# A change to a kernel

A Trainium2 kernel in raw Bass. Each change is traced through the code before it is run; then its result is given, and at the end why.

## The inputs

The reference program's inputs, by name, type and shape:

~~~text
x: float32 [16, 128, 256]
fside_S2_0: float32 [128]
ctx_2048: float32 [16, 128, 256]
g_xattn: float32 [2]
g_ffn: float32 [2]
L0_xattn_k: float32 [16, 256]
L0_ffn_Wr: float32 [256, 8]
L0_ffn_Wg: float32 [8, 256, 176]
L0_ffn_Wu: float32 [8, 256, 176]
L0_ffn_Wd: float32 [8, 176, 256]
L0_ffn_Sg: float32 [256, 704]
L0_ffn_Su: float32 [256, 704]
L0_ffn_Sd: float32 [704, 256]
L0_ffn_Wsg: float32 [256, 1]
L1_ffn_gate_w: float32 [8, 256]
L1_ffn_w_up: float32 [704, 256]
L1_ffn_w_gate: float32 [704, 256]
L1_ffn_w_down: float32 [256, 704]
L1_ffn_up_A: float32 [8, 16, 256]
L1_ffn_up_B: float32 [8, 704, 16]
L1_ffn_gate_A: float32 [8, 16, 256]
L1_ffn_gate_B: float32 [8, 704, 16]
L1_ffn_down_A: float32 [8, 16, 704]
L1_ffn_down_B: float32 [8, 256, 16]
~~~

## The kernel

This version passes the check below. Parts that the changes do not touch are left out, as marked.

~~~python
from contextlib import ExitStack
import concourse.bass as bass
from concourse import mybir
F32 = mybir.dt.float32
F32R = mybir.dt.float32r
BF16 = mybir.dt.bfloat16
I32 = mybir.dt.int32
ALU = mybir.AluOpType
ACT = mybir.ActivationFunctionType
AX_X = mybir.AxisListType.X
P = 128
B = 16
D = 256
DT = D // P
G = 4
BG = B // G
# ... lines 17 to 19 left out
E = 8
RANK = 16
F0, FS = 176, 704
EJ = E * F0 // P
# ... lines 24 to 30 left out
W1K = 8
W1C = W1N // W1K
NR = E + 2
# ... lines 34 to 46 left out
PHASES = 4
class Count:
    def __init__(self, sem):
        self.sem, self.base, self.n = sem, 0, 0
    def mark(self, ins):
        ins.then_inc(self.sem, 1)
# ... lines 53 to 60 left out
def flamingo_kernel(nc, x, ctx_nat, ctx_half, ctx_t, ctx_one, filt, bias, gates, w0, wr, w1, gw, ramp_in, out):
    es = ExitStack()
    with es:
        sb = lambda name, shape, dt=F32: es.enter_context(nc.sbuf_tensor(name, shape, dt))
        sem = lambda name: es.enter_context(nc.semaphore(name))
        bank = [es.enter_context(nc.psum_tensor(f"bank{i}", [P, 1024], F32)) for i in range(4)]
        X = sb("X", [P, B, D])
        ident = sb("ident", [P, P])
# ... lines 69 to 74 left out
        ramp = sb("ramp", [P, E])
        wr_sb = sb("wr_sb", [P, DT, NR])
        gw_sb = sb("gw_sb", [P, DT, E])
# ... lines 78 to 104 left out
        yb = [bank[0][:, 0:512], bank[0][:, 512:1024]]
        TV, WB, OB = bank[1], bank[2], bank[3]
# ... lines 107 to 110 left out
        xH = R1[:, r_at:r_at + DT * NT].rearrange("p (k t) -> p k t", k=DT)
        xL = R1[:, r_at + 2 * NT:r_at + 4 * NT].rearrange("p (k t) -> p k t", k=DT)
# ... lines 113 to 117 left out
        xT = xT.rearrange("p (k t) -> p k t", k=DT)
        b_silu, b_scaled = (A1[:, i * 2 * NT:(i + 1) * 2 * NT].rearrange("p (u t) -> p u t", u=2) for i in range(2))
        b_h, b_comb = (A1[:, i * 2 * NT:(i + 1) * 2 * NT].rearrange("p (u t) -> p u t", u=2) for i in (2, 3))
        G_, U_ = [bank[0][:, 0:512], bank[1][:, 0:512]], [bank[0][:, 512:1024], bank[1][:, 512:1024]]
        TP, DN = bank[2], bank[3]
        (lg, es_, eq, rk, oh1, oh2, l2) = carve(small, [BG * NR, BG * (E + 1), BG * E, BG * E, BG * E, BG * E, BG * E])
# ... lines 124 to 128 left out
        qT = A1[:, 4096:5120].rearrange("p (b k t) -> p b k t", b=BG, k=DT)
        qn = A1[:, 5120:6144].rearrange("p (b d) -> p b d", b=BG)
        kbd_ = A1[:, 7168:15360]
        kbd = kbd_.rearrange("p (r b k h t) -> p r b k h t", r=2, b=2, k=DT, h=HH)
# ... lines 133 to 138 left out
        S_, PTP, O_, OT, TQ = bank[0:2], bank[2], bank[3][:, 0:HEADS * OS], bank[3][:, 512:768], bank[3][:, 768:1024]
        w1H, w1L = R1[:, 0:W1N], R1[:, W1N:2 * W1N]
        (dsilu_, dcb_, dxT_, dM2_, dscaled_, dc1_, dc2_, dw_) = carve(
            A1, [2 * NT, G * 2 * NT, G * DT * NT, G * NT, 2 * NT, 2 * NT, 2 * NT, 3 * NT])
        dxT = dxT_.rearrange("p (g k t) -> p g k t", g=G, k=DT)
        dcb = dcb_.rearrange("p (g r t) -> p g r t", g=G, r=2)
# ... lines 145 to 149 left out
        dhot = d_tmp.bitcast(BF16).rearrange("p (r b t) -> p r b t", r=2, b=B)
        dsilu, dscaled, dc1, dc2 = (v.rearrange("p (u t) -> p u t", u=2) for v in (dsilu_, dscaled_, dc1_, dc2_))
        (dst_, dmv_, dvar, dtmp, drs, dnb) = carve(dM2_, [B * 6, B * 2, B, B, B, B])
        (dlg_, deq_, dl2_, do1_, do2_, drk, dtop, dctok, cT_) = carve(
            A1[:, 31 * NT:], [B * E, B * E, B * E, B * E, B * E, B, 2 * B, 2 * B, P])
        dstat = dst_.rearrange("p (b s) -> p b s", b=B)
        dmv = dmv_.rearrange("p (b s) -> p b s", b=B)
        dlg, deq, dl2, do1, do2 = (v.rearrange("p (b e) -> p b e", b=B) for v in (dlg_, deq_, dl2_, do1_, do2_))
        cT = cT_[0:2 * B, :]
# ... lines 159 to 167 left out
        mneg, mtop, msum, mrcp = (small[0:2 * B, 300 + i:301 + i] for i in range(4))
# ... lines 169 to 178 left out
        consts_ready = sem("consts_ready")
        x0_loaded, xrest_loaded = sem("x0_loaded"), sem("xrest_loaded")
        gates_loaded, small_loaded, toep_loaded = sem("gates_loaded"), sem("small_loaded"), [sem("toep_loaded0"), sem("toep_loaded1")]
        ctxN_loaded = sem("ctxN_loaded")
        ctxT_loaded = [sem("ctxT_loaded0"), sem("ctxT_loaded1")]
        stg_loaded = [sem("stg_loaded0"), sem("stg_loaded1")]
        wH_ready, wL_ready = sem("wH_ready"), sem("wL_ready")
        gate_ready = sem("gate_ready")
        dve_step = sem("dve_step")
        ve_ready, sd_ready, ln_ready, vN_ready = sem("ve_ready"), sem("sd_ready"), sem("ln_ready"), sem("vN_ready")
        vtp_ready, vT_ready, bvx_ready, w_ready, t_done = (
            sem("vtp_ready"), sem("vT_ready"), sem("bvx_ready"), sem("w_ready"), sem("t_done"))
        kv_ready, y_ready, z_ready, z4_ready, o_ready, a_done = (
            sem("kv_ready"), sem("y_ready"), sem("z_ready"), sem("z4_ready"), sem("o_ready"), sem("a_done"))
        xturned, xT_ready, xH_ready, xL_ready = sem("xturned"), sem("xT_ready"), sem("xH_ready"), sem("xL_ready")
        logits_ready, expin_ready, exp_ready, spread_ready, spread_turned, comb_ready = (
            sem("logits_ready"), sem("expin_ready"), sem("exp_ready"), sem("spread_ready"), sem("spread_turned"),
            sem("comb_ready"))
        gu_ready, silu_ready, scaled_ready, h_ready, hH_ready, hL_ready, down_done, b_done = (
            sem("gu_ready"), sem("silu_ready"), sem("scaled_ready"), sem("h_ready"), sem("hH_ready"), sem("hL_ready"),
            sem("down_done"), sem("b_done"))
        kbd_zeroed, qT_turned, qT_ready = sem("kbd_zeroed"), sem("qT_turned"), sem("qT_ready")
        kbd_loaded = [sem("kbd_loaded0"), sem("kbd_loaded1")]
        va_loaded = [sem("va_loaded0"), sem("va_loaded1")]
        stg1_loaded = [sem("stg1_loaded0"), sem("stg1_loaded1")]
        w1H_ready, w1L_ready = sem("w1H_ready"), sem("w1L_ready")
        ot_zeroed, ot_taken, o_turned = sem("ot_zeroed"), sem("ot_taken"), sem("o_turned")
        scores_ready, shifted, exp_done, p_turned, pT_ready, pv_done, o_read, c_done = (
            sem("scores_ready"), sem("shifted"), sem("exp_done"), sem("p_turned"), sem("pT_ready"), sem("pv_done"),
            sem("o_read"), sem("c_done"))
        d_logits, tops_ready, tops_turned, topmax_ready, cexp_ready, c_ready, c_back, ctok_ready = (
            sem("d_logits"), sem("tops_ready"), sem("tops_turned"), sem("topmax_ready"), sem("cexp_ready"),
# ... lines 211 to 217 stand in the diff
        cH_ready, cL_ready, sH_ready, sL_ready, ddown_done = (
            sem("cH_ready"), sem("cL_ready"), sem("sH_ready"), sem("sL_ready"), sem("ddown_done"))
        w_mixed, w_sum, wsH_ready, wsL_ready, dn_ready, d_done = (
            sem("w_mixed"), sem("w_sum"), sem("wsH_ready"), sem("wsL_ready"), sem("dn_ready"), sem("d_done"))
        out_stored = sem("out_stored")
        block = es.enter_context(nc.Block())
        SPLIT_AT = (2, 6, 10, 14)
        CH = len(SPLIT_AT)
        @block.sync
        def _(sp):
            sp.dma_start(X[:, 0:BG, :], x[0:BG].rearrange("b p d -> p b d")).then_inc(x0_loaded, 16)
            sp.dma_start(gate_in[:], gates.partition_broadcast(P)).then_inc(gates_loaded, 16)
            sp.dma_start(bias_c[:], bias.rearrange("(p a) -> p a", a=1)).then_inc(gates_loaded, 16)
            for s in range(2):
                sp.dma_start(ctxT[:, s], ctx_half[0, s]).then_inc(ctxT_loaded[s], 16)
            sp.dma_start(toep[:, 0:TOEP_H], filt[:, 0:TOEP_H]).then_inc(toep_loaded[0], 16)
            sp.dma_start(ctxN, ctx_nat[0:BG].rearrange("b p d -> p b d")).then_inc(ctxN_loaded, 16)
            sp.dma_start(toep[:, TOEP_H:], filt[:, TOEP_H:]).then_inc(toep_loaded[1], 16)
            sp.dma_start(X[:, BG:B, :], x[BG:B].rearrange("b p d -> p b d")).then_inc(xrest_loaded, 16)
            sp.dma_start(ramp[:], ramp_in.partition_broadcast(P)).then_inc(small_loaded, 16)
            sp.dma_start(wr_sb[:], wr.rearrange("p (k n) -> p k n", k=DT)).then_inc(small_loaded, 16)
            sp.dma_start(gw_sb[:], gw.rearrange("p (k n) -> p k n", k=DT)).then_inc(small_loaded, 16)
# ... lines 240 to 263 left out
            if PHASES == 2:
                sp.wait_ge(b_done, 1 + 2 * G)
            def keys(g, r):
                src = ctx_t[bass.ds(g, 1)].rearrange("a p (k b) t -> (a p) b k t", k=DT)
# ... lines 268 to 274 left out
            def weights1(g, r):
                if not isinstance(g, int) or g > 0:
                    sp.wait_ge(w1L_ready, 2 * g + r - 1)
                sp.dma_start(stg1[r], w1[bass.ds(2 * g + r, 1)].rearrange("a p n -> (a p) n")
                             ).then_inc(stg1_loaded[r], 16)
            if PHASES > 2:
# ... lines 281 to 294 left out
                sp.wait_ge(c_done, B)
            if PHASES > 3:
# ... lines 297 to 305 left out
        def _(pool):
# ... lines 307 to 310 left out
            c.mark(nc.gpsimd.memset(ident[:], 0.0))
# ... lines 312 to 314 left out
            c.mark(nc.gpsimd.affine_select(out=ident[:], in_=ident[:], compare_op=ALU.not_equal, fill=1.0, base=0,
# ... lines 316 to 323 left out
            c.mark(nc.gpsimd.tensor_copy(identb[:], ident[:]))
# ... lines 325 to 346 left out
            if PHASES > 2:
# ... lines 348 to 350 left out
            def split_low1(g, r):
# ... lines 352 to 354 left out
                nc.gpsimd.tensor_tensor(w1L[:, dst], stg1[r], w1H[:, dst].bitcast(F32), ALU.subtract
                                        ).then_inc(w1L_ready, 1)
            if PHASES > 2:
# ... lines 358 to 360 left out
            if PHASES > 3:
# ... lines 362 to 364 left out
                pool.wait_ge(dM_ready, 2 * G)
# ... lines 366 to 370 left out
        def _(act):
            act.wait_ge(gates_loaded, 32)
            nc.scalar.activation(gate[:], gate_in[:], ACT.Tanh).then_inc(gate_ready, 1)
            def normed(g, dst, phase=0):
                act.wait_ge(ln_ready, G * phase + g + 1)
                for b in range(BG):
                    nc.scalar.activation(dst[:, b:b + 1, :], X[:, bass.ds(g * BG + b, 1), :], ACT.Identity,
                                         bias=nb[:, b:b + 1], scale=rs[:, b:b + 1]).then_inc(vN_ready, 1)
# ... lines 379 to 382 left out
            def a_turned(g, first=False):
# ... lines 384 to 386 left out
                for k in range(DT):
                    nc.scalar.activation(vT[:, k * BG:(k + 1) * BG, :], TV[:, k * NT:(k + 1) * NT], ACT.Copy
                                         ).then_inc(vT_ready, 1)
            def split_high(g, c):
                n = g * CH + c
                act.wait_ge(stg_loaded[c % 2], (g * (CH // 2) + c // 2 + 1) * 16)
                nc.scalar.activation(w0H[:, bass.ds(n, 1), :], stg[:, c % 2:c % 2 + 1, :], ACT.Copy).then_inc(wH_ready, 1)
# ... lines 394 to 400 left out
            def norm_one(g, b, dst, phase):
                if b == 0:
                    act.wait_ge(ln_ready, G * phase + g + 1)
                nc.scalar.activation(dst[:, b:b + 1, :], X[:, bass.ds(g * BG + b, 1), :], ACT.Identity,
                                     bias=nb[:, b:b + 1], scale=rs[:, b:b + 1]).then_inc(vN_ready, 1)
# ... lines 406 to 412 left out
            def b_turned(g):
                act.wait_ge(xturned, g + 1)
                if not (isinstance(g, int) and g == 0):
                    act.wait_ge(xL_ready, 2 * g)
                nc.scalar.activation(xT, TP[:].rearrange("p (k t) -> p k t", k=DT), ACT.Copy).then_inc(xT_ready, 1)
            def b_exp(g):
                act.wait_ge(expin_ready, g + 1)
                nc.scalar.activation(es_, es_, ACT.Exp).then_inc(exp_ready, 1)
            def b_high_x(g):
                act.wait_ge(xT_ready, g + 1)
                for k in range(DT):
                    nc.scalar.activation(xH[:, k], xT[:, k], ACT.Copy).then_inc(xH_ready, 1)
            def b_take_comb(g):
                act.wait_ge(spread_turned, g + 1)
                nc.scalar.activation(b_comb, TP[:].rearrange("p (r t) -> p r t", r=2), ACT.Copy).then_inc(comb_ready, 1)
# ... lines 428 to 433 left out
            def b_high(g, j):
# ... lines 435 to 440 left out
                nc.scalar.activation(hH[0:pr, j % 2], b_h[0:pr, j % 2], ACT.Copy).then_inc(hH_ready, 1)
            def b_tiles(g, more):
                for j in range(1, J0):
# ... lines 444 to 454 left out
                    if not more and 10 <= j < 14 and PHASES > 2:
# ... lines 456 to 462 left out
            if PHASES > 1:
                for b in range(BG):
                    b_norm(0, b)
            for c in range(J0 - CH * (G - 1)):
                split_high(G - 1, c)
                if PHASES > 1 and c == 1:
                    b_turned(0)
                if PHASES > 1 and c == 3:
                    b_exp(0)
            if PHASES > 1:
# ... lines 473 to 479 left out
            def c_high(g, r):
                n = 2 * g + r
                act.wait_ge(stg1_loaded[r], 16 * (g + 1))
                nc.scalar.activation(w1H[:, bass.ds(n * W1C, W1C)], stg1[r], ACT.Copy).then_inc(w1H_ready, 1)
            def c_exp(g, k):
                n = 8 * g + k
                act.wait_ge(shifted, n + 1)
                nc.scalar.activation(E_[:, k % 2], E_[:, k % 2], ACT.Exp).then_inc(exp_done, 1)
            def c_evac(g, k):
# ... lines 489 to 494 left out
                nc.scalar.activation(PT_[:, k % 2], PTP[:].rearrange("p (h k) -> p h k", h=HH), ACT.Copy
                                     ).then_inc(pT_ready, 1)
            def c_take_q(g, b):
                act.wait_ge(qT_turned, BG * g + b + 1)
                act.wait_ge(scores_ready, 8 * (g - 1) + 2 * b + 2)
                nc.scalar.activation(qT[:, b], TQ.rearrange("p (k t) -> p k t", k=DT), ACT.Copy).then_inc(qT_ready, 1)
            def c_take_ot(g, k):
                act.wait_ge(pv_done, 1 + 8 * g + k + 1)
                nc.scalar.activation(ot_, OT, ACT.Copy).then_inc(ot_taken, 1)
            def d_norm(g):
                if g == 0:
                    act.wait_ge(scores_ready, 8 * G)
                act.wait_ge(ln_ready, 3 * G + (1 if g < G - 1 else 2))
                if g >= 2:
                    act.wait_ge(xturned, G + g - 1)
                for b in range(BG):
                    t = g * BG + b
                    nc.scalar.activation(dxn[:, g % 2, b], X[:, t], ACT.Identity, bias=dnb[:, t:t + 1],
                                         scale=drs[:, t:t + 1]).then_inc(vN_ready, 1)
            def c_steps(g, more):
                for k in range(8):
                    if more and k in TURN_AT:
                        c_take_q(g + 1, TURN_AT.index(k))
                    if k < 7 or more:
                        c_evac(g + (k + 1) // 8, (k + 1) % 8)
                    c_take_ot(g, k)
                    if k < 6 or more:
                        c_exp(g + (k + 2) // 8, (k + 2) % 8)
                    if more and k in (3, 4):
                        if k == 3:
                            act.wait_ge(qT_turned, BG * (g + 1))
                        for b in ((0, 1), (2, 3))[k - 3]:
# ... lines 527 to 534 stand in the diff
                for b in range(BG):
                    nc.scalar.activation(qT[:, b], bank[2][:, b * D:(b + 1) * D].rearrange("p (k t) -> p k t", k=DT),
                                         ACT.Copy).then_inc(qT_ready, 1)
                c_exp(0, 0)
                c_exp(0, 1)
                c_evac(0, 0)
                c_first = True
                with act.Fori(0, G - 1) as g:
# ... lines 543 to 560 stand in the diff
                    nc.scalar.activation(dst[:, g], bank[g % 2][:, r * 512:(r + 1) * 512], ACT.Copy
                                         ).then_inc(dM_ready, 1)
            def d_high_x(g):
                for k in range(DT):
                    nc.scalar.activation(xH[:, k], dxT[:, bass.ds(g, 1), k], ACT.Copy).then_inc(xH_ready, 1)
            def d_high_z(g):
                for n, r in enumerate(Z_ORDER):
                    act.wait_ge(zm_ready, 4 * g + n + 1)
                    nc.scalar.activation(dzH[:, r], dz[r], ACT.Copy).then_inc(zH_ready, 1)
            def d_silu(g, j, k, first=False):
                i = at_ev[j, k]
                pr = TAIL if j == SJ - 1 else P
                act.wait_ge(ev_ready, NE * g + i + 1)
                if not first:
                    act.wait_ge(ch_ready, 1 + NE * g + i - 1)
                nc.scalar.activation(dsilu[0:pr, i % 2], U_[j % 2][0:pr], ACT.Silu).then_inc(dsilu_ready, 1)
            def d_high_first(g, j, first=False):
                pr = TAIL if j == SJ - 1 else P
                act.wait_ge(ch_ready, 1 + NE * g + at_ev[j, 0] + 1)
                if not first:
                    act.wait_ge(ddown_done, 1 + SJ * g + j - 1)
                nc.scalar.activation(dcH[0:pr, j % 2], dc1[0:pr, j % 2], ACT.Copy).then_inc(cH_ready, 1)
            def d_high_sum(g, j):
                pr = TAIL if j == SJ - 1 else P
                act.wait_ge(sum_ready, SJ * g + j + 1)
                nc.scalar.activation(dsH[0:pr, j % 2], dc2[0:pr, j % 2], ACT.Copy).then_inc(sH_ready, 1)
# ... lines 587 to 589 left out
            def d_tiles(g, more):
                for j in range(1, SJ):
                    d_silu(g, j, 0)
                    d_silu(g, j - 1, 1)
                    if more and j == SJ - 1:
                        act.wait_ge(ev_ready, NE * g + at_ev[SJ - 1, 0] + 1)
                        d_high_x(g + 1)
# ... lines 597 to 604 left out
                nc.scalar.activation(dwH, dw[:, 2], ACT.Copy).then_inc(wsH_ready, 1)
                if more:
                    d_first(g + 1)
            if PHASES > 3:
# ... lines 609 to 614 left out
        def _(dve):
            step = Count(dve_step)
            def link(ins):
                step.mark(ins)
                dve.wait_ge(dve_step, step.value())
# ... lines 620 to 626 left out
            def run_all(chain):
                take(chain, len(chain))
            def take(chain, n):
                for op in chain[:n]:
                    op()
                del chain[:n]
# ... lines 633 to 684 left out
            def a_skip(g):
                dve.wait_ge(w_ready, g + 1)
                Xg = X[:, bass.ds(g * BG, BG), :]
                link(nc.vector.tensor_tensor(vN, WB[:].rearrange("p (b d) -> p b d", b=BG), ctxN, ALU.mult))
# ... lines 689 to 700 left out
            def a_heads(g, more):
                route = route_chain(0) if PHASES > 1 and not more else []
                for h in range(LEAD, NH0 + LEAD if more else NH0):
# ... lines 704 to 708 left out
                    take(beside, 2)
# ... lines 710 to 718 left out
                    take(beside, 2)
# ... lines 720 to 723 left out
                    if h == NH0 + 1:
                        if not isinstance(g, int):
                            a_stats(g + 2, gate[:, 0:1], g)
                        elif PHASES > 1:
                            a_stats(0, None, g)
                run_all(route)
            def top2_chain(lg, eq, rk, l2, m1, m2, dst1, dst2):
                n = lg.shape[1]
                order = ramp[:].unsqueeze(1).to_broadcast([P, n, E])
                def first_max(src, mx, dst):
                    wide = lambda v: v.unsqueeze(2).to_broadcast([P, n, E])
                    return [
                        chained(lambda: nc.vector.tensor_reduce(mx, src, AX_X, ALU.max)),
                        chained(lambda: nc.vector.tensor_tensor(eq, src, wide(mx), ALU.is_equal)),
                        chained(lambda: nc.vector.tensor_tensor(eq, eq, order, ALU.mult)),
                        chained(lambda: nc.vector.tensor_reduce(rk, eq, AX_X, ALU.max)),
# ... lines 740 to 743 left out
            def route_chain(g):
                tops = top2_chain(lg[:, :, 0:E], eq, rk[:, :, 0], l2, m1, m2, oh1, oh2)
# ... lines 746 to 748 left out
                def shared():
                    dve.wait_ge(dve_step, step.value())
                    nc.vector.tensor_scalar(es_[:, :, E], lg[:, :, E], -1.0, None, ALU.mult).then_inc(expin_ready, 1)
                def total():
                    dve.wait_ge(exp_ready, g + 1)
                    step.mark(nc.vector.tensor_reduce(den[:, 0:BG], es_[:, :, 0:E], AX_X, ALU.add))
# ... lines 755 to 757 left out
                return [logits] + tops[:5] + [
                    free(lambda: nc.vector.tensor_tensor(es_[:, :, 0:E], lg[:, :, 0:E],
                                                         m1.unsqueeze(2).to_broadcast([P, BG, E]), ALU.subtract)),
# ... lines 761 to 763 left out
                    chained(lambda: nc.vector.tensor_scalar(den[:, BG:], es_[:, :, E], 1.0, None, ALU.add)),
                    chained(lambda: nc.vector.reciprocal(rcp, den)),
                    chained(lambda: nc.vector.tensor_tensor(oh1, oh1, es_[:, :, 0:E], ALU.mult)),
                    chained(lambda: nc.vector.tensor_tensor(oh1, oh1, rcp[:, 0:BG].unsqueeze(2).to_broadcast([P, BG, E]),
                                                            ALU.mult)),
                    chained(lambda: nc.vector.tensor_copy(spread[:, 0].rearrange("p b (e r) -> p b e r", e=E),
                                                          oh1.unsqueeze(3).to_broadcast([P, BG, E, RANK]))),
                    spread_gate]
            N_ROUTE = 1 + 11 + 1 + 1 + 1 + 1 + 1 + 1 + 1 + 1
            def b_low_x(g):
                for k in range(DT):
# ... lines 775 to 777 left out
            def b_hidden(g, j, beside=()):
# ... lines 779 to 784 left out
                if beside:
                    take(beside, 2)
# ... lines 787 to 795 left out
            def b_tiles(g, more):
                if more:
                    norm, route = stats_chain(g + 1, None), route_chain(g + 1)
                else:
                    norm, route = stats_chain(0, HD ** -0.5) if PHASES > 2 else [], []
                for j in range(1, J0):
                    beside = norm or (route if j > 11 else [])
                    b_hidden(g, j, beside)
                    take(beside, 1)
# ... lines 805 to 808 left out
                    take(beside, 2)
# ... lines 810 to 819 left out
            def c_shift(g, k, beside=()):
# ... lines 821 to 824 left out
                step.mark(nc.vector.tensor_reduce(mx[:, u], S, AX_X, ALU.max))
                found = step.value()
                if beside:
                    take(beside, 2)
# ... lines 829 to 831 left out
                if beside:
                    take(beside, 2)
                dve.wait_ge(dve_step, found)
                if not (isinstance(n, int) and n < 2):
                    dve.wait_ge(p_turned, n - 1)
                nc.vector.scalar_tensor_tensor(out=E_[:, u], in0=S, scalar=MASKED,
                                               in1=mx[:, u].unsqueeze(2).to_broadcast([P, HH, P]),
                                               op0=ALU.max, op1=ALU.subtract).then_inc(shifted, 1)
            def c_finish(g, b):
                t = BG * g + b
                dve.wait_ge(o_turned, 2 * t + 2)
                O = O_.rearrange("p (h e) -> p h e", h=HEADS)
                link(nc.vector.reciprocal(r16, O[:, :, HD]))
                nc.vector.scalar_tensor_tensor(out=otmp, in0=O[:, :, 0:HD], scalar=gate[:, 1:2],
                                               in1=r16.unsqueeze(2).to_broadcast([P, HEADS, HD]),
                                               op0=ALU.mult, op1=ALU.mult).then_inc(o_read, 1)
                dve.wait_ge(o_read, 1 + t + 1)
                Xt = X[:, bass.ds(t, 1), :]
                nc.vector.tensor_tensor(Xt, Xt, otmp.rearrange("p h e -> p (h e)").unsqueeze(1), ALU.add
                                        ).then_inc(c_done, 1)
            def d_shift(lo, hi):
# ... lines 853 to 858 stand in the diff
                    dve.wait_ge(c_done, B - BG)
                for k in range(8):
                    if k < 6 or more:
# ... lines 862 to 871 stand in the diff
            def d_take_x(g):
                dve.wait_ge(xturned, G + g + 1)
# ... lines 874 to 890 stand in the diff
                nc.vector.memset(scrap[:], 0.0).then_inc(tops_ready, 1)
                run_all(tops[7:])
                dve.wait_ge(dve_step, step.value())
                for r, hot in enumerate((do1, do2)):
                    ins = nc.vector.tensor_scalar(dhot[:, r].rearrange("p b (e r) -> p b e r", e=E),
                                                  hot.unsqueeze(3).to_broadcast([P, B, E, RANK]), LORA_ALPHA, None,
                                                  ALU.mult)
# ... lines 898 to 916 stand in the diff
                    nc.vector.tensor_tensor(xL[:, k], dxT[:, bass.ds(g, 1), k], xH[:, k].bitcast(F32), ALU.subtract
                                            ).then_inc(xL_ready, 1)
            def d_split_z(g):
                dve.wait_ge(dMD_ready, g + 1)
                for n, r in enumerate(Z_ORDER):
                    dve.wait_ge(z_psum, 2 * g + n % 2 + 1)
                    m = (dM1[:, bass.ds(g, 1)] if r % 2 == 0 else dMD).bitcast(F32)
                    nc.vector.tensor_tensor(dz[r], (U_, G_)[r // 2][0], m, ALU.mult).then_inc(zm_ready, 1)
                for n, r in enumerate(Z_ORDER):
                    dve.wait_ge(zH_ready, 4 * g + n + 1)
                    nc.vector.tensor_tensor(dzL[:, r], dz[r], dzH[:, r].bitcast(F32), ALU.subtract
                                            ).then_inc(zL_ready, 1)
            def d_rows(g, j, k):
                i = at_ev[j, k]
                pr = TAIL if j == SJ - 1 else P
                dst = (dc1, dc2)[k]
                dve.wait_ge(ev_ready, NE * g + i + 1)
                nc.vector.tensor_tensor(dscaled[0:pr, i % 2], G_[j % 2][0:pr], dcb[0:pr, bass.ds(g, 1), k], ALU.mult
                                        ).then_inc(dscaled_ready, 1)
                dve.wait_ge(dsilu_ready, NE * g + i + 1)
                dve.wait_ge(dscaled_ready, NE * g + i + 1)
# ... lines 938 to 953 left out
            def d_mix(g):
                dve.wait_ge(ddown_done, 1 + SJ * (g + 1))
                nc.vector.tensor_tensor(dw[:, 1], bank[2][:, 512:1024], dM1[:, bass.ds(g, 1)].bitcast(F32), ALU.mult
                                        ).then_inc(w_mixed, 1)
                nc.vector.tensor_copy(dw[:, 2], bank[2][:, 512:1024]).then_inc(w_mixed, 1)
                dve.wait_ge(w_mixed, 1 + 4 * g + 2)
                nc.vector.tensor_tensor(dw[:, 0], bank[2][:, 0:512], dw[:, 2], ALU.subtract).then_inc(w_mixed, 1)
# ... lines 961 to 976 left out
            def d_tiles(g, more):
                for j in range(1, SJ):
                    d_rows(g, j, 0)
                    d_rows(g, j - 1, 1)
                    if more and j == SJ - 1:
                        d_low_x(g + 1)
# ... lines 983 to 1003 left out
            for h in range(LEAD):
# ... lines 1005 to 1010 left out
                take(norm, 9)
# ... lines 1012 to 1024 left out
            if PHASES > 1:
# ... lines 1026 to 1036 left out
            if PHASES > 2:
# ... lines 1038 to 1048 left out
            if PHASES > 3:
                dve.wait_ge(c_done, B)
# ... lines 1051 to 1056 left out
        def _(pe):
            pe.wait_ge(consts_ready, 8)
            def a_turn(g, first=False):
# ... lines 1060 to 1062 left out
                for k in range(DT):
                    for b in range(BG):
                        mm = nc.tensor.transpose(TV[:, (k * BG + b) * P:(k * BG + b + 1) * P],
                                                 vN[:, b, k * P:(k + 1) * P], ident[:])
# ... lines 1067 to 1093 left out
            def a_sum(g):
                pe.wait_ge(z4_ready, 1 + NH0 * (g + 1))
                pe.wait_ge(a_done, 1 + 2 * g)
                for b in range(BG):
                    for k in range(DT):
                        for i in range(HALF):
                            mm = nc.tensor.matmul(OB[:, b * D + k * P:b * D + (k + 1) * P], z4[:, k * BG + b, i, :],
                                                  ident[:], start=(i == 0), stop=(i == HALF - 1),
# ... lines 1102 to 1118 left out
            def b_turn(g):
# ... lines 1120 to 1124 left out
                for k in range(DT):
                    for b in range(BG):
                        mm = nc.tensor.transpose(TP[:, (k * BG + b) * P:(k * BG + b + 1) * P],
                                                 xn[:, b, k * P:(k + 1) * P], ident[:])
                mm.then_inc(xturned, 1)
            def b_logits(g):
                pe.wait_ge(xT_ready, g + 1)
                for b in range(BG):
                    for k in range(DT):
                        mm = nc.tensor.matmul(TP[:, b * NR:(b + 1) * NR], xT[:, k, b * P:(b + 1) * P], wr_sb[:, k],
                                              start=(k == 0), stop=(k == DT - 1), skip_group_check=True)
                mm.then_inc(logits_ready, 1)
            def b_spread(g):
                pe.wait_ge(spread_ready, g + 1)
                for r in range(2):
                    for b in range(BG):
                        mm = nc.tensor.transpose(TP[:, (r * BG + b) * P:(r * BG + b + 1) * P], spread[:, r, b],
                                                 ident[:])
                mm.then_inc(spread_turned, 1)
            def b_gate_up(g, j):
# ... lines 1145 to 1151 left out
                for at, dst in ((0, G_[j % 2]), (2 * P, U_[j % 2])):
# ... lines 1153 to 1155 left out
                    for wX, mX in ((w0H, xH), (w0L, xH), (w0H, xL)):
                        for k in range(DT):
# ... lines 1158 to 1174 left out
            def b_tiles(g, more):
                for j in range(1, J0):
# ... lines 1177 to 1183 left out
                    if not more and j == 15 and PHASES > 2:
                        pe.wait_ge(vN_ready, BG * (2 * G + 1))
                        for b in range(BG):
                            for k in range(DT):
                                mm = nc.tensor.transpose(bank[2][:, b * D + k * P:b * D + (k + 1) * P],
                                                         qn[:, b, k * P:(k + 1) * P], ident[:])
# ... lines 1190 to 1208 left out
            def c_turn_p(g, k):
# ... lines 1210 to 1212 left out
                for h in range(HH):
                    mm = nc.tensor.transpose(PTP[:, h * P:(h + 1) * P], E_[:, k % 2, h], ident[:])
# ... lines 1215 to 1225 left out
            def c_turn_o(g, k):
                n = 8 * g + k
                b, kk = k // 2, k % 2
                pe.wait_ge(ot_taken, n + 1)
                if kk == 0:
                    pe.wait_ge(o_read, 1 + BG * g + b)
                for c in range(2):
                    mm = nc.tensor.transpose(O_[:, (2 * kk + c) * P:(2 * kk + c + 1) * P], ot[:, c], ident[:])
                mm.then_inc(o_turned, 1)
            def c_turn_q(g, b):
                pe.wait_ge(vN_ready, BG * (2 * G + g) + b + 1)
                pe.wait_ge(qT_ready, BG * g + b)
                for k in range(DT):
                    mm = nc.tensor.transpose(TQ[:, k * P:(k + 1) * P], qn[:, b, k * P:(k + 1) * P], ident[:])
                mm.then_inc(qT_turned, 1)
            def d_turn(g):
                pe.wait_ge(vN_ready, BG * (3 * G + g + 1))
                if g >= 2:
                    pe.wait_ge(xT_ready, G + g - 1)
                for k in range(DT):
                    for b in range(BG):
                        mm = nc.tensor.transpose(bank[g % 2][:, (k * BG + b) * P:(k * BG + b + 1) * P],
                                                 dxn[:, g % 2, b, k * P:(k + 1) * P], ident[:])
                mm.then_inc(xturned, 1)
            def c_steps(g, more):
                for k in range(8):
                    if k < 6 or more:
                        c_scores(g + (k + 2) // 8, (k + 2) % 8)
                    if more and k in TURN_AT:
                        pe.wait_ge(ot_taken, 8 * g + k)
                        c_turn_q(g + 1, TURN_AT.index(k))
                    if k < 7 or more:
                        c_turn_p(g + (k + 1) // 8, (k + 1) % 8)
                    if k:
                        c_turn_o(g, k - 1)
# ... lines 1261 to 1271 stand in the diff
                    (a[0], m[1]) for a, m in pairs]
                for n, (a, m) in enumerate(prods):
                    mm = nc.tensor.matmul(dst, a, m, start=start and n == 0, stop=stop and n == len(prods) - 1,
                                          skip_group_check=skip)
                return mm
            def d_router(g):
                pe.wait_ge(xT_ready, G + g + 1)
# ... lines 1279 to 1285 stand in the diff
                for r in range(2):
                    pe.wait_ge(hot_ready[r], 1)
                    if r == 0 and g >= 2:
                        pe.wait_ge(dM_ready, 2 * (g - 1))
                    for b in range(BG):
                        mm = nc.tensor.matmul(bank[g % 2][:, (r * BG + b) * P:(r * BG + b + 1) * P],
                                              dhot[:, r, g * BG + b], identb[:], start=True, stop=True,
                                              skip_group_check=True)
# ... lines 1294 to 1327 stand in the diff
                    a = [((w1H[:, r * D + k * P:r * D + (k + 1) * P], w1L[:, r * D + k * P:r * D + (k + 1) * P]),
                          (xH[:, k], xL[:, k])) for k in range(DT)]
                    three(dst, a).then_inc(z_psum, 1)
            def d_base(g, j):
                pr = TAIL if j == SJ - 1 else P
                if j >= 2:
                    pe.wait_ge(dsilu_ready, NE * g + at_ev[j - 2, 1] + 1)
                else:
                    pe.wait_ge(zm_ready, 4 * (g + 1))
                if j == 0:
                    pe.wait_ge(zL_ready, 4 * g + 2)
                for at, dst, zr_ in ((0, U_[j % 2], 0), (2 * P, G_[j % 2], 2)):
                    if j >= 2 and zr_ == 2:
                        pe.wait_ge(dscaled_ready, NE * g + at_ev[j - 2, 1] + 1)
                    a = [(tuple(w[:, 0:pr] for w in w1_tile(j, at + k * P, P)), (xH[:, k], xL[:, k]))
                         for k in range(DT)]
                    lora = tuple(w[:, 0:pr] for w in w1_tile(j, 4 * P + at // 2, P))
                    mm = three(dst[0:pr], a + [(lora, (dzH[:, zr_], dzL[:, zr_]))], skip=True)
                mm.then_inc(ev_ready, 1)
            def d_delta(g, j):
                pr = TAIL if j == SJ - 1 else P
# ... lines 1349 to 1356 left out
            def d_down(g, j):
# ... lines 1358 to 1366 left out
                three(bank[2][:, 0:512], [(wa, (dsH[0:pr, j % 2], dsL[0:pr, j % 2]))], **ends)
                three(bank[2][:, 512:1024], [(wa, (dcH[0:pr, j % 2], dcL[0:pr, j % 2]))], **ends)
# ... lines 1369 to 1380 left out
            def d_tiles(g, more):
# ... lines 1382 to 1387 left out
                if more:
                    pe.wait_ge(dsilu_ready, NE * g + at_ev[SJ - 2, 1] + 1)
                    pe.wait_ge(dscaled_ready, NE * g + at_ev[SJ - 2, 1] + 1)
                    d_adapters_in(g + 1)
# ... lines 1392 to 1396 left out
            for h in range(2, NH0):
                a_conv(G - 1, h)
                if PHASES > 1:
                    if h == 4:
                        b_turn(0)
                    if h == 7:
                        b_logits(0)
            a_sum(G - 1)
            if PHASES > 1:
                b_spread(0)
            if PHASES > 1:
                pe.wait_ge(wL_ready, J0)
                b_gate_up(0, 0)
                with pe.Fori(0, G - 1) as g:
                    b_tiles(g, True)
                b_tiles(G - 1, False)
            if PHASES > 2:
                pe.wait_ge(b_done, 1 + 2 * G)
                c_scores(0, 0)
                c_scores(0, 1)
                c_turn_p(0, 0)
                pe.wait_ge(ot_zeroed, 1)
                with pe.Fori(0, G - 1) as g:
                    c_steps(g, True)
                c_steps(G - 1, False)
# ... lines 1422 to 1429 stand in the diff
                d_tiles(G - 1, False)
def kernel(**inputs):
    import numpy as np
    import concourse.bacc as bacc
    from concourse.bass_utils import run_bass_kernel_spmd
    a = {k: np.asarray(v) for k, v in inputs.items()}
    def halves(w):
        return w.reshape(DT, P, -1).transpose(1, 0, 2)
    def padded(w, n, axis):
        pad = [(0, 0)] * w.ndim
        pad[axis] = (0, n - w.shape[axis])
        return np.pad(w, pad)
    def expert_cols(w):
        w = w.transpose(1, 0, 2).reshape(D, P, EJ).transpose(0, 2, 1)
        return halves(w.reshape(D, -1)).reshape(P, DT, EJ, P)
    def plain_cols(w):
        return halves(padded(w, SJ * P, 1)).reshape(P, DT, SJ, P)
    def rows(w):
        return padded(w, SJ * P, 0).reshape(SJ, P, -1).transpose(1, 0, 2)
    gate0 = np.concatenate([expert_cols(a["L0_ffn_Wg"]), plain_cols(a["L0_ffn_Sg"])], 2)
    up0 = np.concatenate([expert_cols(a["L0_ffn_Wu"]), plain_cols(a["L0_ffn_Su"])], 2)
# ... lines 1451 to 1464 left out
    w1 = np.concatenate([ab, w1_tiles.transpose(1, 0, 2).reshape(P, -1)], 1).reshape(P, W1K, W1C).transpose(1, 0, 2)
    ctx_one = np.concatenate([a["ctx_2048"].reshape(B, P, HEADS, HD), np.ones((B, P, HEADS, 1), np.float32)], 3)
# ... lines 1467 to 1469 left out
    ctx_t = a["ctx_2048"].reshape(G, BG, P, DT, P).transpose(0, 4, 3, 1, 2).reshape(G, P, DT * BG, P)
    ctx_half = ctx_t.reshape(G, P, DT * BG, 2, P // 2).transpose(0, 3, 1, 2, 4)
    arrays = {
        "x": a["x"], "ctx_nat": a["ctx_2048"], "ctx_half": ctx_half,
        "ctx_t": ctx_t, "ctx_one": ctx_one, "filt": filt, "bias": a["fside_S2_0"],
        "gates": np.concatenate([a["g_xattn"], a["g_ffn"]]), "w0": w0, "wr": wr, "w1": w1, "gw": gw,
        "ramp": np.arange(E, 0, -1).astype(np.float32),
# ... lines 1477 to 1480 left out
    out = nc.dram_tensor("out", (B, P, D), F32, kind="ExternalOutput").ap()
# ... lines 1482 to 1484 left out
~~~

## The check

Each version is built for the chip and then run in the instruction-level simulator with its race detector on. The run must end, and the outputs must be finite and agree with the reference within bounds. A version can fail by a data race, a semaphore race, a deadlock, NaN or inf, wrong values, a read of memory that it has not written, or a refusal by the build. The simulator fills memory that was never written with NaN and refuses most reads of bytes that still belong to an earlier tile.

## Change 1, to the kernel above

~~~diff
--- before.py
+++ after.py
@@ -211,7 +211,7 @@
             sem("c_ready"), sem("c_back"), sem("ctok_ready"))
         hot_ready = [sem("hot_ready0"), sem("hot_ready1")]
         dM_turned, dM_ready, dMD_ready = sem("dM_turned"), sem("dM_ready"), sem("dMD_ready")
-        dcb_turned, dcb_ready = sem("dcb_turned"), sem("dcb_ready")
+        dcb_turned, dcb_ready = sem("dcb_turned"), [sem("dcb_ready0"), sem("dcb_ready1")]
         z_psum, zm_ready, zH_ready, zL_ready = sem("z_psum"), sem("zm_ready"), sem("zH_ready"), sem("zL_ready")
         ev_ready, dsilu_ready, dscaled_ready, ch_ready, sum_ready = (
             sem("ev_ready"), sem("dsilu_ready"), sem("dscaled_ready"), sem("ch_ready"), sem("sum_ready"))
@@ -527,8 +527,9 @@
                             norm_one(g + 1, b, qn, 2)
                     if k in (1, 5):
                         c_high(g, k // 4)
-                    if not more and PHASES > 3 and k >= 6:
-                        d_norm(k - 6)
+                if not more and PHASES > 3:
+                    d_norm(0)
+                    d_norm(1)
             if PHASES > 2:
                 act.wait_ge(qT_turned, BG)
                 act.wait_ge(b_done, 1 + 2 * G)
@@ -543,18 +544,29 @@
                     c_steps(g, True)
                 c_steps(G - 1, False)
             def d_choose():
+                for g in range(2):
+                    act.wait_ge(xturned, G + g + 1)
+                    nc.scalar.activation(dxT[:, g], bank[g][:].rearrange("p (k t) -> p k t", k=DT), ACT.Copy
+                                         ).then_inc(xT_ready, 1)
                 d_norm(2)
+                act.wait_ge(xT_ready, G + 1)
+                d_high_x(0)
                 d_norm(3)
                 act.wait_ge(topmax_ready, 1)
-                nc.scalar.activation(cT, bank[3][0:2 * B, 512:512 + P], ACT.Exp, bias=mneg, accum_out=msum
+                nc.scalar.activation(cT, bank[2][0:2 * B, 512:512 + P], ACT.Exp, bias=mneg, accum_out=msum
                                      ).then_inc(cexp_ready, 1)
                 d_take_masks(0)
                 act.wait_ge(c_ready, 1)
                 nc.scalar.activation(cT, cT, ACT.Copy, scale=mrcp).then_inc(cexp_ready, 1)
                 for g in range(1, G):
                     d_take_masks(g)
-                d_high_x(0)
+                d_take_weights(0)
                 d_high_z(0)
+                d_take_weights(2)
+            def d_take_weights(g):
+                act.wait_ge(dcb_turned, g + 1)
+                nc.scalar.activation(dcb[:, g], bank[3][:].rearrange("p (r t) -> p r t", r=2), ACT.Copy
+                                     ).then_inc(dcb_ready[0], 1)
             def d_take_masks(g):
                 act.wait_ge(dM_turned, g + 1)
                 for r, dst in enumerate((dM1, dM2)):
@@ -853,6 +865,7 @@
                 return [free(lambda b=b: nc.vector.bn_stats(dstat[:, b, :], X[:, b])) for b in range(lo, hi)
                         ] + shift_chain(dstat[:, lo:hi], dmv[:, lo:hi], dvar[:, lo:hi], dtmp[:, lo:hi],
                                         drs[:, lo:hi], dnb[:, lo:hi], None)
+            last = []
             def c_steps(g, more):
                 norm = stats_chain(g + 1, HD ** -0.5) if more else []
                 if not more and PHASES > 3:
@@ -862,10 +875,13 @@
                         c_shift(g + (k + 2) // 8, (k + 2) % 8, norm)
                     take(norm, 4)
                     if not more and PHASES > 3:
-                        if k == 3:
+                        if k == 1:
                             norm = d_shift(0, B - BG)
-                        if k == 5:
+                        if k == 6:
                             run_all(norm)
+                        if k == 7:
+                            last.extend(d_shift(B - BG, B))
+                            take(last, BG - 1)
                     if k and k % 2 == 0:
                         c_finish(g, k // 2 - 1)
                 c_finish(g, BG - 1)
@@ -874,17 +890,13 @@
                 nc.vector.tensor_copy(dxT[:, g], bank[g % 2][:].rearrange("p (k t) -> p k t", k=DT)
                                       ).then_inc(xT_ready, 1)
             def d_choose():
-                last = d_shift(B - BG, B)
-                take(last, BG)
-                dve.wait_ge(w1L_ready, W1K)
-                d_take_x(0)
-                take(last, 8)
-                d_take_x(1)
                 run_all(last)
                 d_take_x(2)
+                d_low_x(0)
+                dve.wait_ge(w1L_ready, W1K)
                 d_take_x(3)
                 dve.wait_ge(d_logits, G)
-                link(nc.vector.tensor_copy(dlg, bank[3][:, 0:B * E].rearrange("p (b e) -> p b e", b=B)))
+                link(nc.vector.tensor_copy(dlg, bank[2][:, 0:B * E].rearrange("p (b e) -> p b e", b=B)))
                 tops = top2_chain(dlg, deq, drk, dl2, dtop[:, 0:B], dtop[:, B:], do1, do2)
                 run_all(tops[:7])
                 dve.wait_ge(dve_step, step.value())
@@ -898,19 +910,21 @@
                     ins.then_inc(hot_ready[r], 1)
                     if r == 0:
                         dve.wait_ge(tops_turned, 1)
-                        link(nc.vector.tensor_reduce(mtop, bank[3][0:2 * B, 512:512 + P], AX_X, ALU.max))
+                        link(nc.vector.tensor_reduce(mtop, bank[2][0:2 * B, 512:512 + P], AX_X, ALU.max))
                         nc.vector.tensor_scalar(mneg, mtop, -1.0, None, ALU.mult).then_inc(topmax_ready, 1)
                 dve.wait_ge(cexp_ready, 1)
                 nc.vector.reciprocal(mrcp, msum).then_inc(c_ready, 1)
                 dve.wait_ge(c_back, 1)
-                nc.vector.tensor_copy(dctok, bank[3][:, 512 + P:512 + P + 2 * B]).then_inc(ctok_ready, 1)
-                for g in range(G):
-                    dve.wait_ge(dcb_turned, g + 1)
-                    nc.vector.tensor_copy(dcb[:, g], bank[2 + g % 2][:].rearrange("p (r t) -> p r t", r=2)
-                                          ).then_inc(dcb_ready, 1)
-                    if g == 0:
-                        d_low_x(0)
+                nc.vector.tensor_copy(dctok, bank[2][:, 512 + P:512 + P + 2 * B]).then_inc(ctok_ready, 1)
+                d_take_weights(1)
                 d_split_z(0)
+                d_take_weights(3)
+                dve.wait_ge(dcb_ready[0], 2)
+                dve.wait_ge(dcb_ready[1], 2)
+            def d_take_weights(g):
+                dve.wait_ge(dcb_turned, g + 1)
+                nc.vector.tensor_copy(dcb[:, g], bank[2][:].rearrange("p (r t) -> p r t", r=2)
+                                      ).then_inc(dcb_ready[1], 1)
             def d_low_x(g):
                 for k in range(DT):
                     dve.wait_ge(xH_ready, 2 * (G + g) + k + 1)
@@ -1261,11 +1275,10 @@
                     if more and k in TURN_AT:
                         pe.wait_ge(qT_ready, BG * (g + 1) + TURN_AT.index(k) + 1)
                     c_values(g, k)
+                c_turn_o(g, 7)
                 if not more and PHASES > 3:
                     pe.wait_ge(shifted, 8 * G)
                     d_turn(0)
-                c_turn_o(g, 7)
-                if not more and PHASES > 3:
                     d_turn(1)
             def three(dst, pairs, start=True, stop=True, skip=False):
                 prods = [(a[0], m[0]) for a, m in pairs] + [(a[1], m[0]) for a, m in pairs] + [
@@ -1279,7 +1292,7 @@
                 for b in range(BG):
                     t = g * BG + b
                     for k in range(DT):
-                        mm = nc.tensor.matmul(bank[3][:, t * E:(t + 1) * E], dxT[:, g, k, b * P:(b + 1) * P],
+                        mm = nc.tensor.matmul(bank[2][:, t * E:(t + 1) * E], dxT[:, g, k, b * P:(b + 1) * P],
                                               gw_sb[:, k], start=(k == 0), stop=(k == DT - 1), skip_group_check=True)
                 mm.then_inc(d_logits, 1)
             def d_masks(g):
@@ -1294,34 +1307,37 @@
                 mm.then_inc(dM_turned, 1)
             def d_weights(g):
                 if g >= 2:
-                    pe.wait_ge(dcb_ready, g - 1)
+                    pe.wait_ge(dcb_ready[g % 2], 1)
                 for r in range(2):
                     for b in range(BG):
                         q = r * B + g * BG + b
-                        mm = nc.tensor.matmul(bank[2 + g % 2][:, (r * BG + b) * P:(r * BG + b + 1) * P],
+                        mm = nc.tensor.matmul(bank[3 - g % 2][:, (r * BG + b) * P:(r * BG + b + 1) * P],
                                               dctok[:, q:q + 1].to_broadcast([P, P]), ident[:], start=True, stop=True,
                                               skip_group_check=True)
                 mm.then_inc(dcb_turned, 1)
             def d_choose():
-                pe.wait_ge(c_done, B)
                 d_router(0)
+                d_router(1)
                 d_turn(2)
-                d_router(1)
+                d_router(2)
                 d_turn(3)
-                d_router(2)
                 d_router(3)
                 pe.wait_ge(tops_ready, 1)
-                nc.tensor.transpose(bank[3][0:2 * B, 512:512 + P], dtop, ident[:]).then_inc(tops_turned, 1)
+                nc.tensor.transpose(bank[2][0:2 * B, 512:512 + P], dtop, ident[:]).then_inc(tops_turned, 1)
                 d_masks(0)
                 d_masks(1)
                 pe.wait_ge(cexp_ready, 2)
-                nc.tensor.matmul(bank[3][:, 512 + P:512 + P + 2 * B], cT, ident[0:2 * B, 0:2 * B], start=True,
+                nc.tensor.matmul(bank[2][:, 512 + P:512 + P + 2 * B], cT, ident[0:2 * B, 0:2 * B], start=True,
                                  stop=True, skip_group_check=True).then_inc(c_back, 1)
                 d_masks(2)
                 d_masks(3)
                 pe.wait_ge(ctok_ready, 1)
-                for g in range(G):
-                    d_weights(g)
+                d_weights(0)
+                d_weights(1)
+                pe.wait_ge(dM_ready, 2 * G)
+                d_adapters_in(0)
+                d_weights(2)
+                d_weights(3)
             def d_adapters_in(g):
                 pe.wait_ge(xL_ready, 2 * (G + g + 1))
                 for r, dst in enumerate((U_[0], G_[0])):
@@ -1422,8 +1438,6 @@
             if PHASES > 3:
                 pe.wait_ge(w1L_ready, W1K)
                 d_choose()
-                pe.wait_ge(dM_ready, 2 * G)
-                d_adapters_in(0)
                 d_base(0, 0)
                 with pe.Fori(0, G - 1) as g:
                     d_tiles(g, True)
~~~

### Trace

1. The hunks, in order (G=4, BG=4, B=16, E=8; NT=512, since `TP[:]` is 1024 wide with k=2).
- `dcb_ready` becomes two semaphores.
- ACT `c_steps`: `d_norm(0)`, `d_norm(1)` move from k=6,7 to after the loop.
- ACT `d_choose`: copies `bank[0]`, `bank[1]` to `dxT[:, 0:2]` and increments `xT_ready`; `d_high_x(0)` comes earlier; Exp reads `bank[2]`; new `d_take_weights(0)`, `(2)` copy `bank[3]` to `dcb`.
- DVE: new list `last`.
- DVE `c_steps`: `d_shift(0, 12)` is built at k=1 and flushed at k=6; at k=7 `d_shift(12, 16)` is built and three ops are taken.
- DVE `d_choose`: `d_take_x(0)`, `(1)` removed, `d_low_x(0)` earlier, `w1L_ready` wait later, `dlg` from `bank[2]`.
- DVE: `mtop`, `dctok` from `bank[2]`; `d_take_weights(1)`, `(3)` from `bank[2]`; two final `dcb_ready` waits.
- PE: `c_turn_o(g, 7)` goes before both `d_turn`s.
- PE `d_router` writes `bank[2]`.
- PE `d_weights` writes `bank[3 - g % 2]`; the `c_done` wait is dropped; `d_choose` is reordered and takes in `d_adapters_in(0)`.
- PE main: the `dM_ready` wait and `d_adapters_in(0)` leave.

2. `xT_ready` with two producers. Phase B leaves it at 4. ACT adds 5 and 6 after `xturned` 5 and 6. Can DVE's increment meet ACT's `wait_ge(xT_ready, G + 1)` or the wait for 6 in `d_router(1)`? `d_take_x(2)` waits `xturned` 7, raised by `d_turn(2)`, which PE issues after `d_router(1)` has waited for 6. `d_take_x(3)` waits `xturned` 8, raised after `d_router(2)` waited for 7. Each of the values 5 to 8 therefore has one possible source.

3. `dxT` placement in A1: `dsilu_` 0:1024, `dcb_` 1024:5120, `dxT` 5120:9216. `dxT[:, 0]` is 5120:6144, which is `qn`. Its last readers are PE's `c_turn_q` transposes, issued before `d_turn(0)`; the Trainium skill, page "PSUM — Partial Sum Buffer", states that matmuls complete in program order, so `xturned` 5 covers them. The phase C tenant of 6144:7168, the place of `stg1` and the tenants of `xH` are left out.

4. ACT's `d_high_x(0)` reads `dxT[:, 0]` behind `act.wait_ge(xT_ready, G + 1)`. `d_low_x(0)` waits `xH_ready` 9 and 10, reads the same `dxT[:, 0]`, and `d_adapters_in(0)` waits `xL_ready` 10. The counts are those of the old order.

5. `d_shift(0, 12)` two steps earlier. `dstat` to `dnb` are carved from `dM2_`, A1 9216:9408, inside `kbd_` (7168:15360, r stride 4096, b stride 2048): r=0, b=1, k=0. Is that still being read by scores? The list is built after `take(norm, 4)` at k=1, so its first op runs in `c_shift(3, 4, norm)` after the reduce of step 4's scores. The body of `c_scores` and the head of `c_shift` are left out. Its reads of X[0:12] stand behind `dve.wait_ge(c_done, B - BG)`.

6. The new k=7 block, run for g=3. `c_finish(3, b)` runs at k=2, 4, 6 and writes X[12], X[13], X[14] with `nc.vector.tensor_tensor(Xt, Xt, otmp..., ALU.add).then_inc(c_done, 1)`, taking `c_done` to 13, 14, 15. That add is the last line of `c_finish`. At k=6 `run_all(norm)` comes before `c_finish(3, 2)`. At k=7 `k < 6 or more` is false, so no `c_shift` runs, and `take(norm, 4)` finds an empty list. The next DVE instructions are `take(last, BG - 1)`: `bn_stats` of X[12], X[13], X[14].

7. What orders `bn_stats(dstat[:, 14, :], X[:, 14])` after the add into X[14]? The only `c_done` waits on DVE are for 12, at the head of `c_steps`, and for 16, before `d_choose`. In the old code all four of these `bn_stats` ran inside `d_choose`, behind `dve.wait_ge(c_done, B)`; the move takes three of them out from behind it. The definition of `free` is left out. The add increments `c_done`, not `dve_step`. The Trainium skill, page "VectorE: DVE Perf Modes", warns that a read after a write on the same engine is not made safe by the drain and that the compiler treats it as needing a semaphore; it also reports that one intervening op removed the stale read on the chip. Two ops intervene here, but no semaphore does. X[12] and X[13] have later DVE waits (`o_read`, `dve_step`) behind their adds; X[14] has none. This is an unordered write and read of SBUF on every schedule.

8. The rest of `last`: `c_finish(3, 3)` writes X[15], then `wait_ge(c_done, B)`, then `run_all(last)` starts with `bn_stats` of X[15]. That one is covered, and `d_norm(3)` waits `ln_ready` 14.

9. Logits into `bank[2]`, which was `PTP`, read by ACT in `c_evac(3, 7)`. `d_router(0)` waits `xT_ready` 5, from a later ACT instruction; the `pT_ready` wait of `c_values` is left out. Columns 0:128 lie in the first 2 KiB bank, columns 512:672 in the second. `dlg` is read after `d_logits` 4. The transpose follows `tops_ready`, `mtop` follows `tops_turned`, Exp follows `topmax_ready`, the `c_back` matmul follows `cexp_ready` 2. The engines take turns on that bank.

10. The dropped `pe.wait_ge(c_done, B)` guarded `bank[3]` (`O_`, `OT`). Its first new writer is `d_weights(0)`, after `ctok_ready`, which DVE raises after its own `c_done` 16 wait. ACT's last read of `OT` is covered by `ot_taken` 32 in `c_turn_o(3, 7)`.

11. Weights. g=0: `bank[3]`, ACT copy, `dcb_ready[0]` 1. g=1: `bank[2]`, written after `ctok_ready`, DVE copy, `dcb_ready[1]` 1. g=2 waits `dcb_ready[0]` 1 and g=3 waits `dcb_ready[1]` 1; each second increment depends on `dcb_turned` 3 or 4, which come after those waits. DVE waits both at 2 before `d_rows` reads `dcb`. ACT and DVE may both read PSUM.

12. Cycles. `d_high_z(0)` needs `zm_ready` from `d_split_z(0)`, which needs `z_psum` from `d_adapters_in(0)`; that needs `dM_ready` 8 and `xL_ready` 10, both issued earlier, and precedes `d_weights(2)`. `d_turn(0)` needs `vN_ready` 52 from `d_norm(0)`, which needs `ln_ready` 13 from the k=6 flush; `c_take_ot(3, 7)` precedes it on ACT. `d_turn(3)` needs `d_norm(3)`, which needs `run_all(last)`, ahead of `d_take_x(2)`. No ring forms.

13. Weighing. First and certain on every schedule is step 7: the read of X[14] at k=7 without a wait for `c_done` 15. The overlaps left open in steps 3 and 5 rest on omitted lines and would be of the same kind. The doubt is whether the detector counts DVE queue order with ops in between as an ordering. The forecast is a data race on X.

Verdict before the run: it fails with a data race (chance of passing: 22 in 100).

### Result

The version failed with a data race.

~~~text
RaceCondition: Single-core race (core 0)
READ(X) without proper synchronization with prior op WRITE(X) which is DVE instruction #939, but this READ is only synchronized with DVE instructions through #938.
Prior Instruction I-3361 : DVE TensorTensor wait:S[o_read]>=16 out=[dt.float32@X_set+3584:[[4096, 128], [1, 256]]] in=[dt.float32@X_set+3584:[[4096, 128], [1, 256]], dt.float32@A1_set+17408:[[17792, 128], [1, 256]]] op=AluOpType.add  update:S[c_done]++1
Current Instruction I-3364 : DVE BNStats out=[dt.float32@A1_set+9300:[[17792, 128], [1, 6]]] in=[dt.float32@X_set+3584:[[4096, 128], [1, 256]]]  update:S[dve_step]++1
~~~

## Trying a fix

Step 7 found this: DVE write I-3361 at X+3584 is X[14], the add that raises `c_done` to 15, and `BNStats` I-3364 reads it while synchronized only through #938. The read needs a DVE wait for `c_done` 15 before `take(last, BG - 1)`.

~~~diff
--- before.py
+++ after.py
@@ -882,4 +882,5 @@
                         if k == 7:
                             last.extend(d_shift(B - BG, B))
+                            dve.wait_ge(c_done, B - 1)
                             take(last, BG - 1)
                     if k and k % 2 == 0:
~~~

The wait counts the adds into X[12], X[13] and X[14], all issued earlier on DVE, so it can be met and orders all three reads. The sixteenth increment is issued after it. X[15] keeps its wait for 16. The remaining risk is a hidden overlap: ACT now writes `dxT[:, 0:2]` and `xH` without the old `w1L_ready` wait upstream, and those left-out placements cannot be checked. Chance of passing: 77 in 100.

The patched version failed with a data race.

~~~text
RaceCondition: Single-core race (core 0)
WRITE(A1) without proper synchronization with prior op READ(A1) which is Pool instruction #120, but this WRITE is only synchronized with Pool instructions through #119.
Prior Instruction I-671 :  PL TensorTensor out=[dt.float32r@R1_set:R[Pool_tmp_682][[30208, 128], [1, 960]]] in=[dt.float32@A1_set+6144:[[17792, 128], [1, 960]], dt.float32@R1_set:R[Pool_tmp_676][[30208, 128], [1, 960]]] op=AluOpType.subtract  update:S[w1L_ready]++1
Current Instruction I-1435 : ACT Activation wait:S[xturned]>=6 out=[dt.float32@A1_set+6144:[[17792, 128], [1, 1024]]] in=[dt.float32@bank1_set:[[1024, 128], [1, 1024]], 0, 1, 0] func=ActivationFunctionType.Copy  update:S[xT_ready]++1
~~~

### A second try, on top of the first

The run shows that the race on X is gone and one it hid now shows. Pool #120, the `split_low1` subtract I-671, reads 960 columns of `stg1` at A1+6144. ACT's I-1435, with `S[xturned]>=6`, writes 1024 columns there: `dxT[:, 1]`, since 5120 + 1024 = 6144. ACT is synchronized with Pool only through #119. Change 1 set this off by moving the copies of `dxT[:, 0:2]` from DVE, where they followed `dve.wait_ge(w1L_ready, W1K)`, to ACT. PE's own wait precedes `d_turn(2)`, after `xturned` 6. A repair has to make ACT wait for all W1K = 8 increments. Placed ahead of the loop, the wait also covers ACT's `d_high_x(0)`, which formerly followed the DVE wait through `xT_ready`.

~~~diff
--- before.py
+++ after.py
@@ -545,4 +545,5 @@
                 c_steps(G - 1, False)
             def d_choose():
+                act.wait_ge(w1L_ready, W1K)
                 for g in range(2):
                     act.wait_ge(xturned, G + g + 1)
~~~

`w1L_ready` at 8 follows the last Pool read of `stg1`, so the copy into A1+6144 is ordered after it. The last `c_high` that Pool needs is issued on ACT in step 5, before this wait, so no ring forms. The later users inherit the order through `xT_ready` and `xH_ready`. The risk left is a further race among the moved `dcb` copies and left-out bodies such as `d_delta`. Chance of passing: 80 in 100.

The patched version passed the check.

The run confirms both waits together; the patched version was not run on a chip. Neither hunk undoes part of the change, and the second cures its race. "has to make ACT wait for all W1K = 8 increments" is unproven: if A1+6144 is `stg1[0]`, its last read, n = 6, gives 7. ACT's old `d_choose` had no wait on `xT_ready` itself: it waited `topmax_ready`, raised after the DVE wait.

## Why change 1 failed

The first rule comes from the message: a read needs a wait or an explicit drain that covers the write, on the same engine too. Before the change all four `bn_stats` ran in `d_choose`, behind `dve.wait_ge(c_done, B)`.

The second rule is the same across engines: a write into bytes that another engine reads must be ordered after that read, for example by a wait that counts its increment or by a chain of waits that leads back to it.

On the chip harm from the first fault is unclear. The Trainium skill, page "VectorE: DVE Perf Modes", says the drain does not make such a read safe, but it also measured that one intervening DVE op removed the stale read; here two intervene.

The trace in hindsight. The forecast of failure was right, and step 7 held on the count of step 6. The result settles the doubt of step 13: the detector does not take DVE queue order with two ops between as ordering. It also confirms the offset 9216 of step 5, and that `free`, whose definition step 7 could not read, adds no covering wait.

Step 3 left the place of `stg1` open. The first try's run closed that question: a `stg1` buffer overlaps `dxT[:, 1]`, and the wait that had guarded it stayed on DVE while the copies went to ACT. That was a second fault, which the trace left unsettled. The `kbd_` overlap of step 5 stands unchanged in the patched version, so the detector finds it ordered.

To carry over. When ops are hoisted above a wait such as `dve.wait_ge(c_done, B)`, or moved to an engine that does not make a wait such as `dve.wait_ge(w1L_ready, W1K)`, list every slice they read or write, find the last conflicting access to each and its semaphore value (two matmuls or transposes on PE apart), and check that a wait that covers it, a chain of waits that leads back to it, or on the same engine an explicit drain, still precedes them, even when both sides share the engine.
